# Four-layer graph network with attention, edge MLP and gated mixing

A Trainium2 kernel in raw Bass, and a series of changes to it. Each change is traced through the code, then its result is given.

The kernel walks 784 tiles of 128 edges in 196 quads, and each quad's one-hot matmuls in `sum_partials` add edge rows per destination within a tile. Gpsimd gathers source rows, the vector engine builds the one-hots, the tensor engine sums into PSUM banks, and the scalar engine copies the sums out and stores them to `part_d[l]`. As each sweep ends, `chain(l)` joins destinations that span tiles by gathering tail rows and scattering results back into `part_d[l]`, whose rows from `EPAD` on are zero-filled beforehand. Node rows are then handled in seven batches of seven blocks, normalised and projected, with some biases added by matmuls of `ones_b` against bf16 pieces in `bias_parts`. Engines and DMA queues are ordered by hand-counted semaphores, with DMA completions adding 16 each and several semaphores given a starting credit.

## The inputs

The reference program's inputs, by name, type and shape:

~~~text
x: float32 [6250, 128]
src: int32 [100000]
dst: int32 [100000]
edge_attr_64: float32 [100000, 64]
edge_weight: float32 [100000]
L1_gnn_ln_g: float32 [128]
L1_gnn_ln_b: float32 [128]
L1_gnn_W_l: float32 [128, 128]
L1_gnn_b_l: float32 [128]
L1_gnn_W_r: float32 [128, 128]
L1_gnn_b_r: float32 [128]
L1_gnn_att: float32 [8, 16]
L1_gnn_bias: float32 [128]
L2_gnn_W1: float32 [320, 128]
L2_gnn_b1: float32 [128]
L2_gnn_W2: float32 [128, 128]
L2_gnn_b2: float32 [128]
L2_gnn_Wn: float32 [128, 128]
L2_gnn_bn: float32 [128]
L2_gnn_gamma: float32 [128]
L2_gnn_beta: float32 [128]
L3_gnn_w_self: float32 [128, 128]
L3_gnn_b_self: float32 [128]
L3_gnn_w_neigh: float32 [128, 128]
L3_gnn_b_neigh: float32 [128]
L3_gnn_w_id: float32 [128, 128]
L3_gnn_b_id: float32 [128]
L3_gnn_a_low: float32 [128, 1]
L3_gnn_ab_low: float32 [1]
L3_gnn_a_high: float32 [128, 1]
L3_gnn_ab_high: float32 [1]
L3_gnn_a_id: float32 [128, 1]
L3_gnn_ab_id: float32 [1]
~~~

## The kernel

This version passes the check below. Parts that the changes do not touch are left out, as marked.

~~~python
from contextlib import ExitStack
import concourse.bass as bass
from concourse import mybir
F32 = mybir.dt.float32
I32 = mybir.dt.int32
U32 = mybir.dt.uint32
BF16 = mybir.dt.bfloat16
ALU = mybir.AluOpType
ACT = mybir.ActivationFunctionType
AX_X = mybir.AxisListType.X
NODES, EDGES, D, REL, HEADS = 6250, 100000, 128, 64, 8
P = 128
HC = D // HEADS
TQ = 4
NIT = 14
QB = 14
NQ = NIT * QB
NT = NQ * TQ
EPAD = NT * P
CH = 7
TP = NT // CH
NB = -(-NODES // P)
NPAD = NB * P
BT = 7
NBAT = NB // BT
QE = TQ * P
RING = 7
ROWW = D + 2 * HEADS
ZROW = EPAD + NT
PROWS = EPAD + 7 * P
XROWS = NPAD + P
BIG = 1.0e38
SLOPE = 0.15
EPS = 1e-5
SLOT, WEIGHT, FIRST, HI, LO = range(5)
assert NT * P >= EDGES and NB % BT == 0 and NT % CH == 0 and QB % RING == 0 and ZROW < PROWS
def gnn_program(nc, x, src_e, dst_t, prev_t, next_t, dst_e, last_row, weight_e, rel_t,
                ln_g, ln_b, W_l, b_l, W_r, b_r, att, bias,
                W1, b1, W2, b2, Wn, bn, gamma, beta,
                w_self, b_self, w_neigh, b_neigh, w_id, b_id,
                a_low, ab_low, a_high, ab_high, a_id, ab_id, out):
    with ExitStack() as ctx:
        def sb(name, shape, dt=F32):
            return ctx.enter_context(nc.sbuf_tensor(name, shape, dt))
        def sem(name):
            return ctx.enter_context(nc.semaphore(name))
        def dram(name, shape, dt=F32):
            return nc.dram_tensor(name, shape, dt, kind="Internal").ap()
        part_d = [dram(f"partial{l}", (PROWS, ROWW if l == 1 else D)) for l in range(4)]
        xl_d, a_d, x3_d = (dram(n, (NPAD, D)) for n in ("xl", "a_src", "x3"))
        xr_d, b_d = (dram(n, (XROWS + NPAD, D)) for n in ("xr_by_rank", "b_by_rank"))
        lrank_d = dram("local_rank", (NT, P), BF16)
        pen_d = dram("scan_penalties", (NT * HEADS, 2 * P))
        rank0_d = dram("first_rank", (NT, 1), I32)
        ident = sb("ident", [P, P])
        iota_row = sb("iota_row", [P, P])
        iota_col = sb("iota_col", [P, 1])
        iota_i = sb("iota_i", [P, P], I32)
        iota_ci = sb("iota_ci", [P, 1], I32)
        tri = sb("tri", [P, P])
        trieq = sb("trieq", [P, P])
        ones = sb("ones", [P, P])
        hmask = sb("hmask", [P, HEADS])
        rec = sb("rec", [P, NT, 5])
        srct = sb("srct", [P, NT + RING * TQ], I32)
        tail_i = sb("tail_i", [TP, CH], I32)
        head_i = sb("head_i", [TP, CH], I32)
        chain_m = sb("chain_m", [TP, CH * (CH + 1) // 2, TP])
        penc = sb("penc", [HEADS, 2, NT])
        node_row = sb("node_row", [P, NB + BT], I32)
        node_xr = sb("node_xr", [P, NB], I32)
        rdeg = sb("rdeg", [P, NB])
        rank0 = sb("rank0", [1, NT], I32)
        w_lr, w_ab = sb("w_lr", [P, 2 * D]), sb("w_ab", [P, 2 * D])
        biases, bias_parts = sb("biases", [3, 5 * D]), sb("bias_parts", [3, 5 * D], BF16)
        b_lr, b_u, b_n = biases[:, 0:2 * D], biases[:, 2 * D:3 * D], biases[:, 3 * D:5 * D]
        b_lr_parts, b_u_parts, b_n_parts = (bias_parts[:, f:t] for f, t in ((0, 2 * D), (2 * D, 3 * D), (3 * D, 5 * D)))
        ones_b, lnb3 = sb("ones_b", [3, P], BF16), sb("lnb3", [P, 3])
        lng, lnb, attc, b1c = (sb(n, [P, 1]) for n in ("lng", "lnb", "attc", "b1c"))
        att_m = sb("att_m", [P, HEADS])
        w1c = sb("w1c", [P, D])
        w2_s, wn_s = sb("w2_s", [P, D]), sb("wn_s", [P, D])
        biasg_b, b2_b, gamma_b, beta_b = (sb(n, [P, D]) for n in ("biasg_b", "b2_b", "gamma_b", "beta_b"))
        w_x, w_n = sb("w_x", [P, 2 * D]), sb("w_n", [P, 2 * D])
        b_x = sb("b_x", [1, 2 * D])
        a_b, ab_b = sb("a_b", [P, 3 * D]), sb("ab_b", [P, 3])
        xa = sb("xa", [P, NB, D])
        srcq = sb("srcq", [P, RING * TQ], I32)
        g = sb("g", [P, RING * TQ, D])
        work = sb("work", [P, 3 * RING * QE])
        win = work[:, 0:RING * QE].rearrange("p (r f) -> p r f", f=D)
        rel = work[:, RING * QE:2 * RING * QE].rearrange("p (s e) -> p s e", e=QE)
        lrb = work[:, 2 * RING * QE:2 * RING * QE + RING * QE // 2].bitcast(BF16).rearrange(
            "p (s e) -> p s e", e=QE)
        pen = work[0:TQ * HEADS, 2 * RING * QE + RING * QE // 2:3 * RING * QE].rearrange(
            "p (s k e) -> p s k e", k=2, e=P)
# ... lines 97 to 134 left out
        def tview(k, dt=F32):
            v = work[0:TP, k * CH * P:(k + 1) * CH * P]
            return (v if dt == F32 else v.bitcast(dt)).rearrange("p (c e) -> p c e", e=P)
# ... lines 138 to 140 left out
        lrank, slotf, sloti = tview(9), tview(10), tview(11, I32)
        zeros = sb("zeros", [P, ROWW])
        def nview(buf, parts=P, dt=F32):
            v = buf[0:parts].rearrange("p b f -> p (b f)")
            return v if dt == F32 else v.bitcast(dt)
# ... lines 146 to 149 left out
        tsm = sb("tsm", [TP, 12, CH])
        rank0_s = sb("rank0_s", [TP, CH], I32)
        tail0_i = sb("tail0_i", [TP, 2, CH], I32)
        xr0_i = sb("xr0_i", [NB, P], I32)
        bank = [ctx.enter_context(nc.psum_tensor(f"bank{i}", [P, 512], F32)) for i in range(8)]
        def part_ps(l, r, t):
            if l == 1:
                return bank[4 + t // 2][:, (t % 2) * ROWW:(t % 2 + 1) * ROWW]
            return bank[4 + 2 * r][:, t * D:(t + 1) * D]
        tables_in, src_in, x_in, weights_in = (sem(n) for n in ("tables_in", "src_in", "x_in", "weights_in"))
        consts_made, zeros_made, zeroed = sem("consts_made"), sem("zeros_made"), sem("zeroed")
        prep_pe, prep_dve, rows_ready, rows_saved, rank0_in = (
            sem(n) for n in ("prep_pe", "prep_dve", "rows_ready", "rows_saved", "rank0_in"))
        pool_step = sem("pool_step")
        gathered = [sem(f"gathered{s}") for s in range(RING)]
        src_idx_ready = sem("src_idx_ready")
        partial_done, partial_copied = sem("partial_done"), sem("partial_copied")
        partial_stored = [sem(f"partial_stored{r}") for r in range(2)]
        onehot_ready = sem("onehot_ready")
# ... lines 169 to 190 left out
        def uses(n, q, ring):
            return (QB // ring) * n + q // ring
        def sweep(eng, stages, span=1, beside=None):
# ... lines 194 to 198 left out
            turns = NIT // span
            with eng.Fori(0, turns - 1) as m:
                for q in range(span * QB):
                    for stage, lead in stages:
# ... lines 203 to 214 left out
        def states(b):
            return xa[:, bass.ds(b * BT, BT), :]
        def col(v):
            return v.rearrange("(p o) -> p o", o=1)
        def row(v):
            return v.rearrange("(o f) -> o f", o=1)
        def bcast(v, parts):
            return v.partition_broadcast(parts)
        block = ctx.enter_context(nc.Block())
        N_WEIGHTS = 31
        @block.sync
        def _(sp):
# ... lines 227 to 233 left out
            loads = [
                (w_lr[:, 0:D], W_l), (w_lr[:, D:], W_r), (w_ab[:, 0:D], W1[0:D, :]), (w_ab[:, D:], W1[D:2 * D, :]),
                (b_lr[:, 0:D], bcast(b_l, 3)), (b_lr[:, D:], bcast(b_r, 3)), (lng[:], col(ln_g)), (lnb[:], col(ln_b)),
                (attc[:], col(att.rearrange("h c -> (h c)"))), (b1c[:], col(b1)), (w1c[0:REL, :], W1[2 * D:, :]),
                (w2_s[:], W2), (wn_s[:], Wn), (b_u, bcast(bn, 3)),
                (biasg_b[:], bcast(bias, P)), (b2_b[:], bcast(b2, P)), (gamma_b[:], bcast(gamma, P)), (beta_b[:], bcast(beta, P)),
                (w_x[:, 0:D], w_self), (w_x[:, D:], w_id),
                (w_n[:, 0:D], w_neigh), (w_n[:, D:], w_neigh),
                (b_x[:, 0:D], row(b_self)), (b_x[:, D:], row(b_id)), (b_n[:, 0:D], bcast(b_neigh, 3)),
                (a_b[:, 0:D], bcast(a_low.rearrange("f o -> (f o)"), P)),
                (a_b[:, D:2 * D], bcast(a_high.rearrange("f o -> (f o)"), P)),
                (a_b[:, 2 * D:], bcast(a_id.rearrange("f o -> (f o)"), P)),
                (ab_b[:, 0:1], bcast(ab_low, P)), (ab_b[:, 1:2], bcast(ab_high, P)), (ab_b[:, 2:3], bcast(ab_id, P))]
            assert len(loads) == N_WEIGHTS
            for to, of in loads:
                sp.dma_start(to, of).then_inc(weights_in, 16)
            sp.wait_ge(rows_ready, 1)
            sp.dma_start(lrank_d.rearrange(by_tile, p=TP), lrank_b).then_inc(rows_saved, 16)
            for k, of in ((0, loc), (1, lastf)):
                for c in range(CH):
                    sp.dma_start(pen_d[c * TP * HEADS:(c + 1) * TP * HEADS, k * P:(k + 1) * P].rearrange(
                        "(p h) e -> p h e", h=HEADS), of[:, c, :].unsqueeze(1).broadcast_to([TP, HEADS, P])
                    ).then_inc(rows_saved, 16)
            with nc.allow_non_contiguous_dma(reason="784 single words, once"):
                sp.dma_start(rank0_d.rearrange("(c p) o -> p (c o)", p=TP), rank0_s[:]).then_inc(rows_saved, 16)
            sp.wait_ge(rows_saved, 16 * (2 + 2 * CH))
            sp.dma_start(rank0[:], rank0_d.rearrange("t o -> o t")).then_inc(rank0_in, 16)
            sp.wait_ge(rank0_in, 16)
            def store_node_rows(to, layer):
                with sp.Fori(0, NBAT) as b:
                    sp.wait_ge(node_out, NBAT * layer + b + 2)
                    sp.dma_start(to[bass.ds(b * (BT * P), BT * P), :].rearrange("(j k) f -> k j f", k=P),
                                 out7[:, :, 0:D]).then_inc(rows_stored, 16)
            def load_windows(l, by_rank):
                def stage(n, q):
                    i, s = n * QB + q, q % RING
                    sp.wait_ge(expanded[l], i + 1)
                    _, first = nc.values_load_multi_w_load_instructions(
                        rank0[0:1, bass.ds(i * TQ, TQ)], engines=[mybir.EngineType.SP], min_val=0, max_val=NPAD,
                        skip_runtime_bounds_check_because="a rank is below the number of nodes")
                    for t in range(TQ):
                        sp.dma_start(win[:, s * TQ + t, :], by_rank[bass.ds(first[t], P), :]).then_inc(loaded[l][s], 16)
                return stage
            store_node_rows(xl_d, 0)
            sp.wait_ge(rank_scattered, 16 * NB)
            sweep(sp, [(load_windows(1, xr_d), 0)])
            store_node_rows(a_d, 1)
            sp.wait_ge(rank_scattered, 32 * NB)
            sweep(sp, [(load_windows(2, b_d), 0)])
            with sp.Fori(0, NBAT) as b:
                sp.wait_ge(state_ready, b + 1)
                sp.dma_start(x3_d[bass.ds(b * (BT * P), BT * P), :].rearrange("(j k) f -> k j f", k=P),
                             x7[:]).then_inc(state_stored, 16)
            with sp.Fori(0, NBAT) as b:
                sp.wait_ge(out_ready, b + 1)
                sp.dma_start(out[bass.ds(b * (BT * P), BT * P), :].rearrange("(j k) f -> k j f", k=P),
                             x7[:]).then_inc(out_stored, 16)
            sp.wait_ge(out_stored, 16 + 16 * NBAT)
            sp.wait_ge(rows_stored, 16 + 32 * NBAT)
            sp.wait_ge(state_stored, 16 + 16 * NBAT)
            for r in range(2):
                sp.wait_ge(partial_stored[r], 16 + 16 * 4 * NQ // 2)
        @block.gpsimd
        def _(pool):
            pool.memset(ones[:], 1.0)
            pool.memset(ones_b[:], 1.0)
            pool.memset(ident[:], 0.0)
            pool.memset(tri[:], 1.0)
            pool.memset(trieq[:], 1.0)
            pool.memset(hmask[:], 1.0)
            pool.iota(iota_i[:], [[1, P]], base=0, channel_multiplier=0)
            pool.iota(iota_ci[:], [[0, 1]], base=0, channel_multiplier=1)
            pool.iota(tail0_i[:, 0, :], [[P * TP, CH]], base=0, channel_multiplier=P)
            pool.iota(tail0_i[:, 1, :], [[TP, CH]], base=EPAD, channel_multiplier=1)
            pool.iota(xr0_i[:], [[1, P]], base=XROWS, channel_multiplier=P)
            pool.drain()
            pool.affine_select(out=ident[:], in_=ident[:], compare_op=ALU.not_equal, fill=1.0, base=0,
                               pattern=[[1, P]], channel_multiplier=-1)
            pool.affine_select(out=tri[:], in_=tri[:], compare_op=ALU.is_gt, fill=0.0, base=0,
                               pattern=[[1, P]], channel_multiplier=-1)
            pool.affine_select(out=trieq[:], in_=trieq[:], compare_op=ALU.is_ge, fill=0.0, base=0,
                               pattern=[[1, P]], channel_multiplier=-1)
            pool.affine_select(out=hmask[:], in_=hmask[:], compare_op=ALU.is_ge, fill=0.0, base=0,
                               pattern=[[-HC, HEADS]], channel_multiplier=1)
            pool.drain()
# ... lines 319 to 322 left out
            def gather_quads(l, table):
                with pool.Fori(0, NIT) as n:
                    for q in range(QB):
                        s = q % RING
# ... lines 327 to 333 left out
            def chain(l):
                w = part_d[l].shape[1]
                early = (CH - 1) * TP
                def rows_in(buf, idx, c, of, done):
                    pool.indirect_dma_start(buf[:, c, 0:w], None, of,
                                            bass.IndirectOffsetOnAxis(idx[:, c:c + 1].bitcast(U32), 0)).then_inc(done, 16)
                for r in range(2):
                    pool.wait_ge(partial_stored[r], 16 + 16 * ((NQ // 2) * l + early // TQ // 2))
                for c in range(CH - 1):
                    rows_in(tails, tail_i, c, part_d[l][0:early * P, :], tails_in)
                for r in range(2):
                    pool.wait_ge(partial_stored[r], 16 + 16 * (l + 1) * NQ // 2)
                if l == 0:
                    pool.wait_ge(zeroed, 16 * 6)
                rows_in(tails, tail_i, CH - 1, part_d[l], last_tails_in)
                if l == 1:
                    for c in range(CH):
                        rows_in(heads, head_i, c, part_d[l], heads_in)
                    pool.wait_ge(chain_dve, 6)
                for c in range(CH):
                    if l != 1 and c in (0, 4):
                        pool.wait_ge(chain_dve, {0: 1, 2: 7, 3: 9}[l] + c // 4)
                    pool.indirect_dma_start(part_d[l], bass.IndirectOffsetOnAxis(head_i[:, c:c + 1].bitcast(U32), 0),
                                            heads[:, c, 0:w], None, **({} if l == 1 else {"compute_op": ALU.add})
                                            ).then_inc(chain_out, 16)
                pool.wait_ge(chain_out, 16 * CH * (l + 1))
            def node_rows_in(l, b):
                w = part_d[l].shape[1]
                pool.wait_ge(node_idx_ready, NBAT * l + b + 1)
                pool.sem_inc(pool_step, 1)
                for r in range(BT):
                    pool.indirect_dma_start(agg[:, r, 0:w], None, part_d[l],
                                            bass.IndirectOffsetOnAxis(nidx[:, r:r + 1].bitcast(U32), 0)
                                            ).then_inc(node_rows, 16)
            def rank_rows_out(l, to, b):
                pool.wait_ge(node_out, NBAT * l + b + 2)
                pool.sem_inc(pool_step, 1)
                for r in range(BT):
                    pool.indirect_dma_start(to, bass.IndirectOffsetOnAxis(xidx[:, r:r + 1].bitcast(U32), 0),
                                            out7[:, r, D:2 * D], None).then_inc(rank_scattered, 16)
            for l, table in enumerate((x, xl_d, a_d, x3_d)):
# ... lines 375 to 380 left out
                if l < 2:
                    by_rank = (xr_d, b_d)[l]
                    for b in range(2):
                        node_rows_in(l, b)
                    with pool.Fori(0, NBAT - 2) as b:
                        node_rows_in(l, b + 2)
                        rank_rows_out(l, by_rank, b)
                    for b in range(NBAT - 2, NBAT):
                        rank_rows_out(l, by_rank, b)
                else:
                    with pool.Fori(0, NBAT) as b:
                        node_rows_in(l, b)
        OWN_BANKS = (2, 3, 5, 7)
        @block.tensor
        def _(pe):
            def mm(to, lhsT, rhs, start=True, stop=True):
                return nc.tensor.matmul(to, lhsT, rhs, start=start, stop=stop, skip_group_check=True)
            def flip(to, src, stop=True):
                k = src.shape[0]
                return nc.tensor.matmul(to, src, ident[0:k, 0:k], start=True, stop=stop, is_transpose=True,
                                        skip_group_check=True)
            pe.sem_inc(partial_done, 2)
            for l in (1, 2):
                pe.sem_inc(expanded[l], RING)
# ... lines 405 to 418 left out
            pe.wait_ge(prep_dve, 3)
            mm(bank[3][0:NB, 0:P], zeros[:, 0:NB], zeros[:, 0:P])
            def sum_partials(l, rhs_of, rhs_ready):
                def stage(n, q):
                    i, r = n * QB + q, q % 2
                    at = NQ * l + i
                    pe.wait_ge(onehot_ready, at + 1)
                    if rhs_ready is None:
                        pe.wait_ge(gathered[q % RING], 16 * TQ * ((NQ // RING) * l + uses(n, q, RING) + 1))
                    else:
                        pe.wait_ge(rhs_ready, i + 3)
                    pe.wait_ge(partial_copied, at + (2 if l == 1 else 1))
                    for t in range(TQ):
                        last = mm(part_ps(l, r, t), onehot[:, r, t, :], rhs_of(q, t))
                    last.then_inc(partial_done, 1)
                return stage
            def gathered_rhs(q, t):
                return g[:, (q % RING) * TQ + t, :]
            def count(n, q):
                i, r = n * QB + q, q % 2
                pe.wait_ge(hist_ready, i + 1)
                for t in range(TQ):
                    last = mm(bank[3][0:NB, 0:P], hi1[:, r, t, :], lo1[:, r, t, :], start=False, stop=False)
                last.then_inc(hist_done, 1)
            def tails_ready(l, c):
                if c == 0:
                    pe.wait_ge(tails_in, 16 * (CH - 1) * (l + 1))
                if c == CH - 1:
                    pe.wait_ge(last_tails_in, 16 * (l + 1))
# ... lines 448 to 458 left out
            def to_columns(src, w, base):
                for r in range(BT):
                    last = flip(bank[base + r // 4][:, (r % 4) * P:(r % 4 + 1) * P], src[:, r, 0:w])
                return last
            def project(layer, w_cat, bias_row, width, per, wait_rows, src):
                with pe.Fori(0, NBAT) as b:
                    done = NBAT * layer + b
                    wait_rows(b)
# ... lines 467 to 473 left out
                    for r in range(BT):
                        to = bank[2 + r // per][:, (r % per) * width:(r % per + 1) * width]
                        last = mm(to, ht7[:, r, :], w_cat, stop=bias_row is None)
                        if bias_row is not None:
                            last = mm(to, ones_b[:], bias_row, start=False)
                    last.then_inc(z_done, 1)
            sweep(pe, [(sum_partials(0, gathered_rhs, None), 0), (count, 0)])
            pe.wait_ge(weights_in, 16 * N_WEIGHTS)
            pe.wait_ge(prep_dve, 4)
            mm(bank[5][0:3, 0:2 * D], lnb3[:], w_lr[:]).then_inc(prep_pe, 1)
            pe.wait_ge(hist_dve, 1)
            mm(bank[2][0:NB, 0:2], tri[0:NB, 0:NB], htot[:]).then_inc(hist_pe, 1)
# ... lines 486 to 509 left out
            def scores_t(n, q):
                i, r = n * QB + q, q % 2
                pe.wait_ge(alpha_copied, i + 3)
                pe.wait_ge(scan_done, i + 1 + RING - 2)
                flip(bank[(3, 6)[r]][0:TQ * HEADS, 0:P], alpha_s[:, r, :]).then_inc(alpha_t_done, 1)
# ... lines 515 to 570 left out
            chain_sums(3)
            with pe.Fori(0, NBAT) as b:
                pe.wait_ge(norm_ready, 3 * NBAT + b + 1)
                pe.wait_ge(xt_copied, 4 * NBAT + b + 1)
# ... lines 575 to 577 left out
                for r in range(BT):
                    to = bank[4 + r // 2][:, (r % 2) * 2 * D:(r % 2 + 1) * 2 * D]
                    mm(to, ht7[:, r, :], w_n[:], stop=False)
                    for k in range(2):
                        mm(to[:, k * D:(k + 1) * D], ident[:], own[:, bass.ds(b * BT + r, 1), :].rearrange("p o f -> p (o f)"),
                           start=False, stop=False)
                    last = mm(to, ones_b[:], b_n_parts, start=False)
                last.then_inc(mix_done, 1)
        @block.scalar
        def _(act):
            act.sem_inc(partial_copied, 2)
            act.sem_inc(alpha_copied, 2)
            act.sem_inc(ex_ready, 2)
            act.sem_inc(hidden_ready, 2)
            act.sem_inc(mix_copied, 1)
            for s in (xt_copied, node_out, applied):
                act.sem_inc(s, 1)
            for s in partial_stored + [rows_stored, state_stored, out_stored]:
                act.sem_inc(s, 16)
            act.dma_start(srct[:], src_e).then_inc(src_in, 16)
            act.wait_ge(src_in, 16)
            for s in range(RING):
                nc.scalar.copy(srcq[:, s * TQ:(s + 1) * TQ], srct[:, s * TQ:(s + 1) * TQ]).then_inc(src_idx_ready, 1)
            act.wait_ge(zeros_made, 1)
            for l in range(4):
                w = part_d[l].shape[1]
                act.dma_start(part_d[l][EPAD:, :].rearrange("(p r) f -> p r f", p=P),
                              zeros[:, 0:w].unsqueeze(1).broadcast_to([P, 7, w])).then_inc(zeroed, 16)
            for to in (xr_d, b_d):
                act.dma_start(to[0:XROWS, :].rearrange("(p r) f -> p r f", p=P),
                              zeros[:, 0:D].unsqueeze(1).broadcast_to([P, XROWS // P, D])).then_inc(zeroed, 16)
            def put_partials(l):
                def stage(n, q):
                    i, r = n * QB + q, q % 2
                    at, w = NQ * l + i, part_d[l].shape[1]
                    act.wait_ge(partial_done, at + 3)
                    act.wait_ge(partial_stored[r], 16 * ((NQ // 2) * l + uses(n, q, 2) + 1))
                    if l == 1:
                        for h in range(2):
                            last = nc.scalar.copy(part_s[:, r, 2 * h:2 * h + 2, :],
                                                  bank[4 + h][:, 0:2 * w].rearrange("p (t f) -> p t f", f=w))
                    else:
                        last = nc.scalar.copy(part_s[:, r, :, 0:w],
                                              bank[4 + 2 * r][:, :].rearrange("p (t f) -> p t f", f=w))
                    last.then_inc(partial_copied, 1)
                    act.wait_ge(partial_copied, at + 3)
                    act.dma_start(part_d[l][bass.ds(i * QE, QE), :].rearrange("(t s) f -> s t f", s=P),
                                  part_s[:, r, :, 0:w]).then_inc(partial_stored[r], 16)
                return stage
            def refill(used, ahead):
                def stage(n, q):
                    i, s = n * QB + q, q % RING
                    act.wait_ge(used, i + 1 + ahead)
                    nc.scalar.copy(srcq[:, s * TQ:(s + 1) * TQ],
                                   srct[:, bass.ds(i * TQ + RING * TQ, TQ)]).then_inc(src_idx_ready, 1)
                return stage
            def load_columns(l):
                def stage(n, q):
                    i, s = n * QB + q, q % RING
                    act.wait_ge(expanded[l], i + 1)
                    if l == 1:
                        act.wait_ge(scan_done, i + 1)
                    act.dma_start(lrb[:, s, :], bcast(lrank_d[bass.ds(i * TQ, TQ), :].rearrange("t e -> (t e)"), P)
                                  ).then_inc(loaded[l][s], 16)
                    if l == 1:
                        act.dma_start(pen[:, s, :, :].rearrange("p k e -> p (k e)"),
                                      pen_d[bass.ds(i * TQ * HEADS, TQ * HEADS), :]).then_inc(loaded[l][s], 16)
                    else:
                        act.dma_start(rel[0:REL, s, :], rel_t[:, bass.ds(i * QE, QE)]).then_inc(loaded[l][s], 16)
                return stage
            def root(count):
                act.wait_ge(var_ready, count + 1)
                nc.scalar.activation(std[:], var[:], ACT.Sqrt).then_inc(std_ready, 1)
# ... lines 651 to 668 left out
            def project_out(layer, roots):
                def batch_roots(b):
                    for k in range(roots):
                        root((0, 2 * NBAT)[layer] + roots * b + k)
                def step(b):
                    batch_roots(b + 1)
                    rows_out(layer, b)
                    columns_out(layer, b + 1).then_inc(xt_copied, 1)
                batch_roots(0)
                columns_out(layer, 0).then_inc(xt_copied, 1)
                step(0)
                with act.Fori(1, NBAT - 1) as b:
                    step(b)
                rows_out(layer, NBAT - 1)
            sweep(act, [(refill(partial_done, 2), 0), (put_partials(0), 0)])
            act.wait_ge(hist_dve, 3)
            act.wait_ge(zeroed, 16 * 6)
            project_out(0, 2)
            def slopes(n, q):
                i, r = n * QB + q, q % 2
                act.wait_ge(expanded[1], i + 1 + RING)
                act.wait_ge(leaky_ready, i + 1)
                nc.scalar.mul(slope[:, r, :], bank[r][:, :], SLOPE).then_inc(slope_ready, 1)
            def copy_scores(n, q):
                i, r = n * QB + q, q % 2
                act.wait_ge(alpha_done, i + 3)
                act.wait_ge(shift_ready, i + 1)
                nc.scalar.copy(alpha_s[:, r, :], bank[2][:, 0:TQ * HEADS]).then_inc(alpha_copied, 1)
            def exponentials(n, q):
                i, r = n * QB + q, q % 2
                act.wait_ge(shift_ready, i + 3)
                act.wait_ge(weighted, i + 1)
                nc.scalar.activation(ex[:, r, :], shifted[:, r, :], ACT.Exp).then_inc(ex_ready, 1)
# ... lines 702 to 708 left out
            def hidden(n, q):
                i, r = n * QB + q, q % 2
                act.wait_ge(expanded[2], i + 1 + RING)
                act.wait_ge(hidden_used, i + 1)
                nc.scalar.activation(hid[:, r, :], bank[r][:, :], ACT.Relu, bias=b1c[:, 0:1]).then_inc(hidden_ready, 1)
            act.wait_ge(rel_cleared, 1)
            sweep(act, [(put_partials(2), 0), (load_columns(2), RING + 1), (hidden, 2),
                        (refill(expanded[2], RING), 2)])
            def apply_norm(of, count, stored):
                act.wait_ge(scale_ready, count + 1)
                act.wait_ge(stored[0], stored[1])
                for r in range(BT):
                    last = nc.scalar.activation(x7[:, r, :], of[:, r, :], ACT.Identity, bias=nshift[:, r:r + 1],
                                                scale=rstd[:, r:r + 1])
                return last
            def new_states(b):
                root(3 * NBAT + 2 * b + 1)
                apply_norm(h7, b, (state_stored, 16 + 16 * b)).then_inc(applied, 1)
                act.drain()
                nc.scalar.copy(states(b), x7[:]).then_inc(state_ready, 1)
            columns_out(2, 0).then_inc(xt_copied, 1)
            with act.Fori(0, NBAT - 1) as b:
                root(3 * NBAT + 2 * b)
                columns_out(2, b + 1).then_inc(xt_copied, 1)
# ... lines 733 to 741 left out
            def own_columns(b, q):
# ... lines 743 to 754 left out
                for k, at in enumerate((STEP_ROOT, STEP_EXP, STEP_EXP2)):
                    if q == at:
                        gate(z_id, k, 3 * b + k)
            sweep(act, [(refill(partial_done, 3 * NQ + 2), 0), (put_partials(3), 0)], 2, own_columns)
            def mix_rows(b):
                act.wait_ge(mix_done, b + 1)
# ... lines 761 to 766 left out
            def squares(b):
                act.drain()
                nc.scalar.activation(mix_sq[:], mix, ACT.Square).then_inc(square_ready, 1)
            def gates(b):
                for k in range(3):
                    gate(z_mix, k, 3 * NBAT + 3 * b + k)
            def results(b):
                apply_norm(y7, NBAT + b, (out_stored, 16 + 16 * b)).then_inc(out_ready, 1)
# ... lines 775 to 791 left out
        def _(dve):
# ... lines 793 to 797 left out
            for s in (u_read, mix_read):
                dve.sem_inc(s, 1)
            v.memset(zeros[:], 0.0).then_inc(zeros_made, 1)
            dve.wait_ge(consts_made, 1)
            v.tensor_copy(iota_row[:], iota_i[:])
# ... lines 803 to 868 left out
            def one_hots(l):
                def stage(n, q):
                    i, r = n * QB + q, q % 2
                    v.tensor_copy(crec[:, r], rec[:, bass.ds(i * TQ, TQ), :])
                    dve.drain()
                    dve.wait_ge(partial_done, NQ * l + i + 1)
                    for t in range(TQ):
                        if l == 0:
                            last = v.tensor_scalar(onehot[:, r, t, :], iota_row[:], crec[:, r, t, SLOT:SLOT + 1],
                                                   crec[:, r, t, WEIGHT:WEIGHT + 1], ALU.is_equal, ALU.mult)
                        else:
                            last = v.tensor_scalar(onehot[:, r, t, :], iota_row[:], crec[:, r, t, SLOT:SLOT + 1],
                                                   None, ALU.is_equal)
                    last.then_inc(onehot_ready, 1)
# ... lines 883 to 890 left out
            def transposed_one_hots(l, per_quad):
                def stage(n, q):
                    i, r, s = n * QB + q, q % 2, q % RING
                    dve.wait_ge(loaded[l][s], 16 * per_quad * (uses(n, q, RING) + 1))
                    dve.wait_ge(expanded[l], i + 1 + RING - 2)
                    v.tensor_scalar(onehot_t[:, r, :], lrb[:, s, :], iota_col[:, 0:1], None,
                                    ALU.is_equal).then_inc(onehot_t_ready[l], 1)
                return stage
            def chain_out_of_psum(l):
                for k in range(2):
                    dve.wait_ge(chain_pe, {0: 1, 2: 6, 3: 8}[l] + k)
                    c0, c1 = 4 * k, min(CH, 4 * k + 4)
                    v.tensor_copy(heads[:, c0:c1, 0:D],
                                  bank[k][0:TP, 0:(c1 - c0) * D].rearrange("p (c f) -> p c f", f=D)).then_inc(chain_dve, 1)
            def norm_stats(of):
                for r in range(BT):
                    v.bn_stats(bst[:, r, :], of[:, r, :])
                dve.drain()
                for r in range(BT):
# ... lines 910 to 922 left out
            def norm_shift(count):
                norm_scale(count)
                v.scalar_tensor_tensor(out=nshift[:], in0=mv[:, :, 0], scalar=-1.0, in1=rstd[:], op0=ALU.mult, op1=ALU.mult)
                dve.drain()
                dve.sem_inc(scale_ready, 1)
            def layer_norm(to, of, count):
                norm_stats(of)
                norm_scale(count)
                for r in range(BT):
                    v.tensor_scalar(to[:, r, :], of[:, r, :], mv[:, r, 0:1], rstd[:, r:r + 1], ALU.subtract, ALU.mult)
                dve.drain()
            def next_indices(b):
                v.tensor_copy(nidx[:], node_row[:, bass.ds(b * BT + BT, BT)]).then_inc(node_idx_ready, 1)
            def bc7(v2):
                return v2.unsqueeze(1).broadcast_to([P, BT, D])
            sweep(dve, [(one_hots(0), 0), (hist_one_hots, 0)])
            dve.wait_ge(weights_in, 16 * N_WEIGHTS)
            v.tensor_copy(lnb3[:], lnb[:, 0:1].broadcast_to([P, 3])).then_inc(prep_dve, 1)
            for c2 in range(CH):
                for c in range(c2 + 1):
# ... lines 943 to 961 left out
            v.tensor_reduce(htot[:, 1:2], hist[:, 1, :], AX_X, ALU.add)
            v.tensor_tensor_scan(hist[:, 2, :], hist[:, 0, :], zeros[0:NB, 0:P], 0.0, ALU.add, ALU.max)
            v.tensor_tensor_scan(hist[:, 3, :], hist[:, 1, :], zeros[0:NB, 0:P], 0.0, ALU.add, ALU.max)
            v.tensor_copy(hist[:, 4, :], xr0_i[:])
            dve.drain()
# ... lines 967 to 996 left out
            dve.wait_ge(hist_pe, 2)
            v.tensor_copy(node_row[:, 0:NB], bank[2][:, P:P + NB])
            v.tensor_copy(node_row[:, NB:NB + BT], bank[2][:, P:P + BT])
            v.tensor_copy(node_xr[:], bank[2][:, P + NB:P + 2 * NB])
            v.tensor_copy(rdeg[:], bank[2][:, P + 2 * NB:P + 3 * NB])
            dve.drain()
            dve.sem_inc(hist_dve, 1)
            v.tensor_copy(nidx[:], node_row[:, 0:BT]).then_inc(node_idx_ready, 1)
            dve.wait_ge(prep_pe, 3)
            v.tensor_tensor(b_lr, b_lr, bank[5][0:3, 0:2 * D], ALU.add)
            v.tensor_scalar(w_lr[:], w_lr[:], lng[:, 0:1], None, ALU.mult)
            v.tensor_scalar(att_m[:], hmask[:], attc[:, 0:1], None, ALU.mult)
            v.tensor_scalar(w_n[:, D:], w_n[:, D:], -1.0, None, ALU.mult)
            v.tensor_scalar(b_n[:, D:], b_n[:, 0:D], -1.0, None, ALU.mult)
            v.memset(w1c[REL:P, :], 0.0)
            dve.drain()
            high, rest, middle = (nview(buf, 3)[:, 0:5 * D] for buf in (x7, h7, y7))
            for part, of in ((high, biases[:]), (middle, rest)):
                v.tensor_copy(bias_parts[:], of)
                dve.drain()
                v.tensor_copy(part, bias_parts[:])
                dve.drain()
                v.tensor_tensor(rest, of, part, ALU.subtract)
                dve.drain()
            v.tensor_scalar(high, high, ident[0:3, 0:1], None, ALU.mult)
            dve.drain()
            v.scalar_tensor_tensor(out=middle, in0=middle, scalar=ident[0:3, 1:2], in1=high, op0=ALU.mult, op1=ALU.add)
            dve.drain()
            v.scalar_tensor_tensor(out=rest, in0=rest, scalar=ident[0:3, 2:3], in1=middle, op0=ALU.mult, op1=ALU.add)
            dve.drain()
            v.tensor_copy(bias_parts[:], rest)
            dve.drain()
            dve.wait_ge(x_in, 16)
            chain_out_of_psum(0)
            with dve.Fori(0, NBAT) as b:
                dve.wait_ge(node_rows, 16 * BT * (b + 1))
                v.tensor_tensor(y7[:], agg[:, :, 0:D], states(b), ALU.add)
                dve.drain()
                next_indices(b)
                layer_norm(x7, y7, 2 * b)
                v.tensor_copy(states(b), x7[:])
                dve.wait_ge(xt_done, b + 1)
                layer_norm(h7, x7, 2 * b + 1)
                dve.sem_inc(norm_ready, 1)
            def leaky(n, q):
                i, r = n * QB + q, q % 2
                dve.wait_ge(slope_ready, i + 1)
                dve.wait_ge(alpha_done, i + 1)
                v.tensor_tensor(hid[:, r, :], bank[r][:, :], slope[:, r, :], ALU.max).then_inc(leaky_ready, 1)
# ... lines 1046 to 1054 left out
            def shift(n, q):
# ... lines 1056 to 1060 left out
                dve.wait_ge(ex_ready, i + 1)
                dve.wait_ge(partial_done, NQ + i + 1)
                v.tensor_tensor(msg[:, r, :, D + HEADS:], top.rearrange("p (t h) -> p t h", h=HEADS),
                                cfirst[:, r, :].unsqueeze(2).broadcast_to([P, TQ, HEADS]), ALU.mult)
                v.tensor_tensor(shifted[:, r, :], alpha_s[:, r, :], top, ALU.subtract).then_inc(shift_ready, 1)
            def weigh(n, q):
# ... lines 1067 to 1070 left out
                v.tensor_tensor(msg[:, r, :, 0:D].rearrange("p t (h c) -> p t h c", c=HC),
                                g[:, s * TQ:(s + 1) * TQ, :].rearrange("p t (h c) -> p t h c", c=HC),
                                exr.unsqueeze(3).broadcast_to([P, TQ, HEADS, HC]), ALU.mult).then_inc(weighted, 1)
            sweep(dve, [(weigh, 1), (run_maxima, 2), (leaky, 4), (one_hots(1), 2), (shift, 2),
                        (transposed_one_hots(1, TQ + 2), 6)])
# ... lines 1076 to 1096 left out
            def per_head(buf, c0, c1):
                return buf[:, c0:c1, 0:D].rearrange("p c (h k) -> p c h k", k=HC)
            def over_channels(k, c0, c1):
                return cexp[:, k, c0:c1, :].unsqueeze(3).broadcast_to([TP, c1 - c0, HEADS, HC])
            for buf, k in ((tails, 0), (heads, 2)):
                v.tensor_tensor(per_head(buf, 0, CH), per_head(buf, 0, CH), over_channels(k, 0, CH), ALU.mult)
# ... lines 1103 to 1115 left out
            dve.sem_inc(chain_dve, 1)
            with dve.Fori(0, NBAT) as b:
                dve.wait_ge(node_rows, 16 * BT * (NBAT + b + 1))
                v.tensor_scalar(rden[:], agg[:, :, D:D + HEADS], 1e-16, None, ALU.add)
# ... lines 1120 to 1122 left out
                v.tensor_tensor(y7[:].rearrange("p b (h c) -> p b h c", c=HC),
                                agg[:, :, 0:D].rearrange("p b (h c) -> p b h c", c=HC),
                                rden[:].unsqueeze(3).broadcast_to([P, BT, HEADS, HC]), ALU.mult)
                dve.drain()
                next_indices(b)
# ... lines 1128 to 1139 left out
            def messages(n, q):
                i, r = n * QB + q, q % 2
                dve.wait_ge(hidden_used, i + 3)
                dve.wait_ge(partial_done, 2 * NQ + i + 1)
                to = msg[:, r, :, 0:D]
                v.tensor_tensor(to, bank[2 + r][:, :].rearrange("p (t f) -> p t f", f=D),
                                b2_b[:].unsqueeze(1).broadcast_to([P, TQ, D]), ALU.add)
                dve.drain()
                v.tensor_scalar(to, to, 0.0, None, ALU.max).then_inc(messages_ready, 1)
# ... lines 1149 to 1171 left out
            def summed(b):
                dve.wait_ge(xt_done, 2 * NBAT + b + 2)
                next_indices(b)
            def normalised(b):
                norm_stats(h7)
                norm_shift(3 * NBAT + 2 * b + 1)
# ... lines 1178 to 1184 left out
            def squared_norm(z):
                v.tensor_scalar(z[:, 1, :], z[:, 1, :], 1e-34, None, ALU.max)
                dve.drain()
                dve.sem_inc(exp_wanted, 1)
# ... lines 1189 to 1258 left out
            def dots(b):
                dve.wait_ge(mix_copied, b + 2)
                v.tensor_tensor(mix_a, mix, a_b[:, 0:2 * D].unsqueeze(1).broadcast_to([P, BT, 2 * D]), ALU.mult)
                dve.drain()
                v.tensor_reduce(z_mix[:, 0, :], mix_a.rearrange(parts, k=2), AX_X, ALU.add)
# ... lines 1264 to 1294 left out
def kernel(**inputs):
# ... lines 1296 to 1298 left out
    def flat(name, count, fill):
        a = np.asarray(inputs[name])
        return np.concatenate([a, np.full((count - a.shape[0],) + a.shape[1:], fill, a.dtype)])
# ... lines 1302 to 1323 left out
    args = {n: nc.dram_tensor(f"in_{n}", a.shape, mybir.dt.from_np(a.dtype), kind="ExternalInput").ap()
            for n, a in arrays.items()}
    res = nc.dram_tensor("out_x", (NPAD, D), F32, kind="ExternalOutput").ap()
# ... lines 1327 to 1330 left out
~~~

## The check

Each version is built for the chip and then run in the instruction-level simulator with its race detector on. The run must end, and the outputs must be finite and agree with the reference within bounds. A version can fail by a data race (a PSUM bank conflict among them), a semaphore race, a deadlock, NaN or inf, wrong values, a read of memory that it has not written, or a refusal by the build. The simulator fills memory that was never written with NaN and refuses most reads of bytes that still belong to an earlier tile.

## Change 1, to the kernel above

~~~diff
--- before.py
+++ after.py
@@ -24,6 +24,7 @@
 BT = 7
 NBAT = NB // BT
 QE = TQ * P
+UNDER_WAY = 42
 RING = 7
 ROWW = D + 2 * HEADS
 ZROW = EPAD + NT
@@ -72,10 +73,10 @@
         rdeg = sb("rdeg", [P, NB])
         rank0 = sb("rank0", [1, NT], I32)
         w_lr, w_ab = sb("w_lr", [P, 2 * D]), sb("w_ab", [P, 2 * D])
-        biases, bias_parts = sb("biases", [3, 5 * D]), sb("bias_parts", [3, 5 * D], BF16)
+        biases, bias_parts = sb("biases", [3, 5 * D]), sb("bias_parts", [P, 5 * D], BF16)
         b_lr, b_u, b_n = biases[:, 0:2 * D], biases[:, 2 * D:3 * D], biases[:, 3 * D:5 * D]
         b_lr_parts, b_u_parts, b_n_parts = (bias_parts[:, f:t] for f, t in ((0, 2 * D), (2 * D, 3 * D), (3 * D, 5 * D)))
-        ones_b, lnb3 = sb("ones_b", [3, P], BF16), sb("lnb3", [P, 3])
+        ones_b, lnb3 = sb("ones_b", [P, P], BF16), sb("lnb3", [P, 3])
         lng, lnb, attc, b1c = (sb(n, [P, 1]) for n in ("lng", "lnb", "attc", "b1c"))
         att_m = sb("att_m", [P, HEADS])
         w1c = sb("w1c", [P, D])
@@ -249,16 +250,26 @@
                 sp.dma_start(to, of).then_inc(weights_in, 16)
             sp.wait_ge(rows_ready, 1)
             sp.dma_start(lrank_d.rearrange(by_tile, p=TP), lrank_b).then_inc(rows_saved, 16)
+            with nc.allow_non_contiguous_dma(reason="784 single words, once"):
+                sp.dma_start(rank0_d.rearrange("(c p) o -> p (c o)", p=TP), rank0_s[:]).then_inc(rows_saved, 16)
+            sp.wait_ge(rows_saved, 16 * 2)
+            sp.dma_start(rank0[:], rank0_d.rearrange("t o -> o t")).then_inc(rank0_in, 16)
+            sp.wait_ge(rank0_in, 16)
+            sp.wait_ge(partial_done, 2 + UNDER_WAY)
             for k, of in ((0, loc), (1, lastf)):
                 for c in range(CH):
                     sp.dma_start(pen_d[c * TP * HEADS:(c + 1) * TP * HEADS, k * P:(k + 1) * P].rearrange(
                         "(p h) e -> p h e", h=HEADS), of[:, c, :].unsqueeze(1).broadcast_to([TP, HEADS, P])
                     ).then_inc(rows_saved, 16)
-            with nc.allow_non_contiguous_dma(reason="784 single words, once"):
-                sp.dma_start(rank0_d.rearrange("(c p) o -> p (c o)", p=TP), rank0_s[:]).then_inc(rows_saved, 16)
+            sp.wait_ge(zeros_made, 1)
+            for l in range(4):
+                w = part_d[l].shape[1]
+                sp.dma_start(part_d[l][EPAD:, :].rearrange("(p r) f -> p r f", p=P),
+                             zeros[:, 0:w].unsqueeze(1).broadcast_to([P, 7, w])).then_inc(zeroed, 16)
+            for to in (xr_d, b_d):
+                sp.dma_start(to[0:XROWS, :].rearrange("(p r) f -> p r f", p=P),
+                             zeros[:, 0:D].unsqueeze(1).broadcast_to([P, XROWS // P, D])).then_inc(zeroed, 16)
             sp.wait_ge(rows_saved, 16 * (2 + 2 * CH))
-            sp.dma_start(rank0[:], rank0_d.rearrange("t o -> o t")).then_inc(rank0_in, 16)
-            sp.wait_ge(rank0_in, 16)
             def store_node_rows(to, layer):
                 with sp.Fori(0, NBAT) as b:
                     sp.wait_ge(node_out, NBAT * layer + b + 2)
@@ -297,6 +308,7 @@
         def _(pool):
             pool.memset(ones[:], 1.0)
             pool.memset(ones_b[:], 1.0)
+            pool.memset(bias_parts[:], 0.0)
             pool.memset(ident[:], 0.0)
             pool.memset(tri[:], 1.0)
             pool.memset(trieq[:], 1.0)
@@ -1012,9 +1024,9 @@
             dve.drain()
             high, rest, middle = (nview(buf, 3)[:, 0:5 * D] for buf in (x7, h7, y7))
             for part, of in ((high, biases[:]), (middle, rest)):
-                v.tensor_copy(bias_parts[:], of)
-                dve.drain()
-                v.tensor_copy(part, bias_parts[:])
+                v.tensor_copy(bias_parts[0:3], of)
+                dve.drain()
+                v.tensor_copy(part, bias_parts[0:3])
                 dve.drain()
                 v.tensor_tensor(rest, of, part, ALU.subtract)
                 dve.drain()
@@ -1024,7 +1036,7 @@
             dve.drain()
             v.scalar_tensor_tensor(out=rest, in0=rest, scalar=ident[0:3, 2:3], in1=middle, op0=ALU.mult, op1=ALU.add)
             dve.drain()
-            v.tensor_copy(bias_parts[:], rest)
+            v.tensor_copy(bias_parts[0:3], rest)
             dve.drain()
             dve.wait_ge(x_in, 16)
             chain_out_of_psum(0)
~~~

The change widens `bias_parts` and `ones_b` to P partitions, clears `bias_parts` on gpsimd, reorders the `rank0` and `pen_d` transfers, and adds zero fills on the sync queue beside those in the scalar block. Two things are to be checked: whether `bias_parts` is zero below its first three rows at every bias matmul, and whether `zeroed` at `16 * 6` implies that each fill region is completely written.

`pool.memset(bias_parts[:], 0.0)` covers all 128 rows and precedes `pool.iota(iota_i[:], [[1, P]], base=0, channel_multiplier=0)` and the first `pool.drain()`. The vector engine reads `iota_i` behind `dve.wait_ge(consts_made, 1)`, and its later writes address `bias_parts[0:3]`. Rows 3 to 127 are therefore zero at every bias matmul, and that place holds.

`zeroed` now counts twelve fills, six from scalar and six from sync, 192 in all. Scalar issues its six before its first sweep. Sync issues its six behind `sp.wait_ge(partial_done, 2 + UNDER_WAY)`, after 42 quads. Scalar's six alone make 96, which opens `pool.wait_ge(zeroed, 16 * 6)`, while sync's fill of `part_d[0][EPAD:]` would carry the count from 96 to 112.

`chain(0)` then scatters `heads` into `part_d[0]` with `compute_op` `ALU.add`, which reads its destination. The Trainium skill's page "DMA: Bandwidth & Descriptors" gives a waited completion semaphore as the only order between two DMAs. The wait at 96 does not cover sync's fill, so the add's read of `part_d[0]` races with that write.

Verdict: it fails with a data race.

Result: the version failed with a data race.

~~~text
RaceCondition: Single-core race (core 0)
READ(partial0) without proper synchronization with prior op WRITE(partial0) that updates zeroed to 112, but this READ only waited on zeroed >= 96. Both are SDMA packets (numbered per (queue, engine) ring, over the whole run, in the order their producers registered them): prior is packets on HWDGE queue of SP (qSPDynamicHW) engines 0,1,2,3,4,5,6,7,8,9,10,11,12,13,14,15 (#55 on engine 0); current is packet #791 on SWDGE queue 0 (qPoolDynamic) engine 3: different DMA queues, and nothing but a waited semaphore orders packets across queues. Remedy: wait the earlier DMA's semaphore before issuing th [cut]
[cut]
~~~

## Change 2, to the kernel above

This one passes the check and is taken as given; a later change starts from it.

~~~diff
--- before.py
+++ after.py
@@ -24,6 +24,7 @@
 BT = 7
 NBAT = NB // BT
 QE = TQ * P
+UNDER_WAY = 42
 RING = 7
 ROWW = D + 2 * HEADS
 ZROW = EPAD + NT
@@ -249,16 +250,26 @@
                 sp.dma_start(to, of).then_inc(weights_in, 16)
             sp.wait_ge(rows_ready, 1)
             sp.dma_start(lrank_d.rearrange(by_tile, p=TP), lrank_b).then_inc(rows_saved, 16)
+            with nc.allow_non_contiguous_dma(reason="784 single words, once"):
+                sp.dma_start(rank0_d.rearrange("(c p) o -> p (c o)", p=TP), rank0_s[:]).then_inc(rows_saved, 16)
+            sp.wait_ge(rows_saved, 16 * 2)
+            sp.dma_start(rank0[:], rank0_d.rearrange("t o -> o t")).then_inc(rank0_in, 16)
+            sp.wait_ge(rank0_in, 16)
+            sp.wait_ge(partial_done, 2 + UNDER_WAY)
             for k, of in ((0, loc), (1, lastf)):
                 for c in range(CH):
                     sp.dma_start(pen_d[c * TP * HEADS:(c + 1) * TP * HEADS, k * P:(k + 1) * P].rearrange(
                         "(p h) e -> p h e", h=HEADS), of[:, c, :].unsqueeze(1).broadcast_to([TP, HEADS, P])
                     ).then_inc(rows_saved, 16)
-            with nc.allow_non_contiguous_dma(reason="784 single words, once"):
-                sp.dma_start(rank0_d.rearrange("(c p) o -> p (c o)", p=TP), rank0_s[:]).then_inc(rows_saved, 16)
+            sp.wait_ge(zeros_made, 1)
+            for l in range(4):
+                w = part_d[l].shape[1]
+                sp.dma_start(part_d[l][EPAD:, :].rearrange("(p r) f -> p r f", p=P),
+                             zeros[:, 0:w].unsqueeze(1).broadcast_to([P, 7, w])).then_inc(zeroed, 16)
+            for to in (xr_d, b_d):
+                sp.dma_start(to[0:XROWS, :].rearrange("(p r) f -> p r f", p=P),
+                             zeros[:, 0:D].unsqueeze(1).broadcast_to([P, XROWS // P, D])).then_inc(zeroed, 16)
             sp.wait_ge(rows_saved, 16 * (2 + 2 * CH))
-            sp.dma_start(rank0[:], rank0_d.rearrange("t o -> o t")).then_inc(rank0_in, 16)
-            sp.wait_ge(rank0_in, 16)
             def store_node_rows(to, layer):
                 with sp.Fori(0, NBAT) as b:
                     sp.wait_ge(node_out, NBAT * layer + b + 2)
@@ -297,6 +308,7 @@
         def _(pool):
             pool.memset(ones[:], 1.0)
             pool.memset(ones_b[:], 1.0)
+            pool.memset(bias_parts[:], 0.0)
             pool.memset(ident[:], 0.0)
             pool.memset(tri[:], 1.0)
             pool.memset(trieq[:], 1.0)
@@ -598,14 +610,6 @@
             act.wait_ge(src_in, 16)
             for s in range(RING):
                 nc.scalar.copy(srcq[:, s * TQ:(s + 1) * TQ], srct[:, s * TQ:(s + 1) * TQ]).then_inc(src_idx_ready, 1)
-            act.wait_ge(zeros_made, 1)
-            for l in range(4):
-                w = part_d[l].shape[1]
-                act.dma_start(part_d[l][EPAD:, :].rearrange("(p r) f -> p r f", p=P),
-                              zeros[:, 0:w].unsqueeze(1).broadcast_to([P, 7, w])).then_inc(zeroed, 16)
-            for to in (xr_d, b_d):
-                act.dma_start(to[0:XROWS, :].rearrange("(p r) f -> p r f", p=P),
-                              zeros[:, 0:D].unsqueeze(1).broadcast_to([P, XROWS // P, D])).then_inc(zeroed, 16)
             def put_partials(l):
                 def stage(n, q):
                     i, r = n * QB + q, q % 2
@@ -1012,9 +1016,9 @@
             dve.drain()
             high, rest, middle = (nview(buf, 3)[:, 0:5 * D] for buf in (x7, h7, y7))
             for part, of in ((high, biases[:]), (middle, rest)):
-                v.tensor_copy(bias_parts[:], of)
-                dve.drain()
-                v.tensor_copy(part, bias_parts[:])
+                v.tensor_copy(bias_parts[0:3], of)
+                dve.drain()
+                v.tensor_copy(part, bias_parts[0:3])
                 dve.drain()
                 v.tensor_tensor(rest, of, part, ALU.subtract)
                 dve.drain()
@@ -1024,7 +1028,7 @@
             dve.drain()
             v.scalar_tensor_tensor(out=rest, in0=rest, scalar=ident[0:3, 2:3], in1=middle, op0=ALU.mult, op1=ALU.add)
             dve.drain()
-            v.tensor_copy(bias_parts[:], rest)
+            v.tensor_copy(bias_parts[0:3], rest)
             dve.drain()
             dve.wait_ge(x_in, 16)
             chain_out_of_psum(0)
~~~

## Change 3, on top of change 2

~~~diff
--- before.py
+++ after.py
@@ -73,10 +73,10 @@
         rdeg = sb("rdeg", [P, NB])
         rank0 = sb("rank0", [1, NT], I32)
         w_lr, w_ab = sb("w_lr", [P, 2 * D]), sb("w_ab", [P, 2 * D])
-        biases, bias_parts = sb("biases", [3, 5 * D]), sb("bias_parts", [3, 5 * D], BF16)
+        biases, bias_parts = sb("biases", [3, 5 * D]), sb("bias_parts", [P, 5 * D], BF16)
         b_lr, b_u, b_n = biases[:, 0:2 * D], biases[:, 2 * D:3 * D], biases[:, 3 * D:5 * D]
         b_lr_parts, b_u_parts, b_n_parts = (bias_parts[:, f:t] for f, t in ((0, 2 * D), (2 * D, 3 * D), (3 * D, 5 * D)))
-        ones_b, lnb3 = sb("ones_b", [3, P], BF16), sb("lnb3", [P, 3])
+        ones_b, lnb3 = sb("ones_b", [P, P], BF16), sb("lnb3", [P, 3])
         lng, lnb, attc, b1c = (sb(n, [P, 1]) for n in ("lng", "lnb", "attc", "b1c"))
         att_m = sb("att_m", [P, HEADS])
         w1c = sb("w1c", [P, D])
~~~

The change allocates `bias_parts` and `ones_b` with P partitions in place of three, so the bias matmuls contract over all 128 rows. Two things are to be checked: whether the rows of `bias_parts` from the fourth on are zero whenever a matmul reads them against `ones_b`, and whether the gpsimd memset of `bias_parts` completes before the vector engine first writes `bias_parts[0:3]`.

`pool.memset(bias_parts[:], 0.0)` and `pool.memset(ones_b[:], 1.0)` name whole tensors, so both now write 128 rows. Every vector write goes to `bias_parts[0:3]`, including the last, `v.tensor_copy(bias_parts[0:3], rest)`. The slices `b_lr_parts`, `b_u_parts` and `b_n_parts` take all rows, and the matmul contracts `ones_b` with them over 128. Rows 0 to 2 carry the high, middle and remaining pieces, selected by `ident[0:3, 0:1]`, `1:2` and `2:3`. The other 125 rows contribute one times zero, so each output row receives the same three-piece bias.

On gpsimd the memset precedes `pool.iota(iota_i[:], [[1, P]], base=0, channel_multiplier=0)` and a `pool.drain()`. The vector engine reads `iota_i` behind `dve.wait_ge(consts_made, 1)`, long before the bias split. The zeros are therefore in place before rows 0 to 2 are overwritten and cannot land on top of them.

Both operands remain BF16, and the row count does not change the bytes held per partition. Every row read is written and the sums are unchanged.

Verdict: it passes the check.

Result: the version passed the check.

## Change 4, to the kernel above

~~~diff
--- before.py
+++ after.py
@@ -254,11 +254,15 @@
                     sp.dma_start(pen_d[c * TP * HEADS:(c + 1) * TP * HEADS, k * P:(k + 1) * P].rearrange(
                         "(p h) e -> p h e", h=HEADS), of[:, c, :].unsqueeze(1).broadcast_to([TP, HEADS, P])
                     ).then_inc(rows_saved, 16)
-            with nc.allow_non_contiguous_dma(reason="784 single words, once"):
-                sp.dma_start(rank0_d.rearrange("(c p) o -> p (c o)", p=TP), rank0_s[:]).then_inc(rows_saved, 16)
+            sp.wait_ge(zeros_made, 1)
+            for l in range(4):
+                w = part_d[l].shape[1]
+                sp.dma_start(part_d[l][EPAD:, :].rearrange("(p r) f -> p r f", p=P),
+                             zeros[:, 0:w].unsqueeze(1).broadcast_to([P, 7, w])).then_inc(zeroed, 16)
+            for to in (xr_d, b_d):
+                sp.dma_start(to[0:XROWS, :].rearrange("(p r) f -> p r f", p=P),
+                             zeros[:, 0:D].unsqueeze(1).broadcast_to([P, XROWS // P, D])).then_inc(zeroed, 16)
             sp.wait_ge(rows_saved, 16 * (2 + 2 * CH))
-            sp.dma_start(rank0[:], rank0_d.rearrange("t o -> o t")).then_inc(rank0_in, 16)
-            sp.wait_ge(rank0_in, 16)
             def store_node_rows(to, layer):
                 with sp.Fori(0, NBAT) as b:
                     sp.wait_ge(node_out, NBAT * layer + b + 2)
~~~

The change replaces the sync queue's store of `rank0_s` and load of `rank0` with zero fills of `part_d`, `xr_d` and `b_d`, leaving the scalar queue's fills in place. Two things are to be checked: whether `rows_saved` reaches the `16 * (2 + 2 * CH)` that the sync queue waits for, and whether `zeroed` at `16 * 6` means that all filled rows have landed.

The stores left on `rows_saved` are one of `lrank_b` and 2 × 7 of `loc` and `lastf`, which make 15 × 16 = 240. The sync queue waits for `16 * (2 + 2 * CH)`, which is 256, so it would park there. `rank0` has also lost its load. Both faults lie behind the new fills in sync's program, so the fills are met first.

Each queue fills `part_d[0][EPAD:]` first, over the same 896 rows. Scalar's fill takes `zeroed` from 0 to 16. Sync's fill stands behind `sp.wait_ge(rows_ready, 1)` and `sp.wait_ge(zeros_made, 1)`, with no wait on `zeroed`. `zeros_made` says that the source buffer is ready and nothing about scalar's transfer. The Trainium skill's page "DMA: Bandwidth & Descriptors" lets only a waited completion semaphore order two DMAs, so the two writes of `part_d[0]` race.

That pair writes identical zeros, so on a chip the pair itself would leave the right bytes. The count fails as well: twelve fills make 192, and 96 no longer means that every row has landed.

Verdict: it fails with a data race.

Result: the version failed with a data race.

~~~text
RaceCondition: Single-core race (core 0)
WRITE(partial0) without proper synchronization with prior op WRITE(partial0) that updates zeroed to 16, but this WRITE only waited on zeroed >= 0. Both are SDMA packets (numbered per (queue, engine) ring, over the whole run, in the order their producers registered them): prior is packets on HWDGE queue of Activation (qActDynamicHW) engines 0,1,2,3,4,5,6,7,8,9,10,11,12,13,14,15 (#1 on engine 0); current is packets on HWDGE queue of SP (qSPDynamicHW) engines 0,1,2,3,4,5,6,7,8,9,10,11,12,13,14,15 (#53 on engine 0): different DMA queues, and nothing but a waited semaphore orders packets across que [cut]
[cut]
~~~
